# A change to a kernel

A Trainium2 kernel in raw Bass. Each change is traced through the code before it is run; then its result is given, and at the end why.

## The inputs

From the reference program:

~~~python
kernel_name = 'mk_lm_tower_d2_tok_ids512_r4_0eac89'
~~~

The reference program's inputs, by name, type and shape:

~~~text
x: int32 [8, 1024]
L0_tok_bin_embeddings: float32 [51, 128]
L0_tok_w1: float32 [1, 128]
L0_tok_b1: float32 [128]
L0_tok_w2: float32 [128, 128]
L0_tok_b2: float32 [128]
L0_attn_ln1_g: float32 [128]
L0_attn_ln1_b: float32 [128]
L0_attn_ln2_g: float32 [128]
L0_attn_ln2_b: float32 [128]
L0_attn_time_decay: float32 [128]
L0_attn_tm_q: float32 [1, 1, 128]
L0_attn_tm_k: float32 [1, 1, 128]
L0_attn_tm_v: float32 [1, 1, 128]
L0_attn_tm_g: float32 [1, 1, 128]
L0_attn_Wq: float32 [128, 128]
L0_attn_Wk: float32 [128, 128]
L0_attn_Wv: float32 [128, 128]
L0_attn_Wg: float32 [128, 128]
L0_attn_Wo: float32 [128, 128]
L0_attn_rms_scale: float32 [128]
L0_attn_W1: float32 [512, 128]
L0_attn_W2: float32 [128, 512]
L0_ffn_Wr: float32 [128, 8]
L0_ffn_W1: float32 [8, 128, 512]
L0_ffn_b1: float32 [8, 512]
L0_ffn_W2: float32 [8, 512, 128]
L0_ffn_b2: float32 [8, 128]
L1_attn_Lambda_re: float32 [128, 64]
L1_attn_Lambda_im: float32 [128, 64]
L1_attn_P: float32 [128, 64, 2]
L1_attn_B: float32 [128, 64, 2]
L1_attn_C: float32 [128, 64, 2]
L1_attn_D: float32 [128]
L1_attn_log_step: float32 [128]
L1_ffn_gate_w: float32 [4, 128]
L1_ffn_thr_w: float32 [1, 128]
L1_ffn_fc1_w: float32 [4, 128, 128]
L1_ffn_lora_A: float32 [4, 128, 16]
L1_ffn_lora_B: float32 [4, 16, 128]
L1_ffn_fc2_w: float32 [4, 128, 128]
~~~

## The kernel

This version passes the check below. Parts that the changes do not touch are left out, as marked.

~~~python
import numpy as np
import concourse.bass as bass
from concourse import mybir
from contextlib import ExitStack
F32 = mybir.dt.float32
I32 = mybir.dt.int32
U32 = mybir.dt.uint32
ALU = mybir.AluOpType
ACT = mybir.ActivationFunctionType
AX = mybir.AxisListType
P = 128
BATCH, SEQ, D = 8, 1024, 128
TILES = SEQ // P
NT = BATCH * TILES
TOK = BATCH * SEQ
HALF = 512
BINS = 51
class Steps:
    def __init__(self, eng, sem, i=0, per=0):
        self.eng, self.sem, self.base, self.per, self.n = eng, sem, i * per, per, 0
# ... lines 21 to 39 left out
    def sem(self, name):
        self.sems.append(self.nc.alloc_semaphore(f"{self.tag}_{name}"))
        return self.sems[-1]
# ... lines 43 to 63 left out
def guess_root(nc, act, dst, var, s_out, s_act, n):
    nc.scalar.activation(dst[:, :], var[:, :], ACT.Ln).then_inc(s_act, 1)
    act.wait_ge(s_act, n + 1)
    nc.scalar.activation(dst[:, :], dst[:, :], ACT.Exp, scale=-0.5).then_inc(s_out, 1)
# ... lines 68 to 81 left out
def row_stats(nc, k, stats, mean, rstd, tag):
    with ExitStack() as ctx:
        m = Mem(nc, ctx, tag, k["banks"])
        var, sq = m.sb("var", [P, NT]), m.sb("sq", [P, NT])
        s_dve, s_var, s_guess, s_act = m.sem("dve"), m.sem("var"), m.sem("guess"), m.sem("act")
        with nc.Block() as block:
            @block.vector
            def _(dve):
                st = Steps(dve, s_dve)
                merge_stats(nc, st, stats[:, :, :], mean[:, :], sq[:, :], var[:, :]).then_inc(s_var, 1)
                dve.wait_ge(s_guess, 1)
                refine_root(nc, st, rstd, var, sq)
            @block.scalar
            def _(act):
                nc.scalar.preload_act_table_set("natural_log_exp_and_others")
                act.wait_ge(s_var, 1)
                guess_root(nc, act, rstd, var, s_guess, s_act, 0)
# ... lines 99 to 161 left out
def embed_tokens(nc, w, k, H, stats):
    with ExitStack() as ctx:
# ... lines 164 to 186 left out
        s_in, s_f, s_w, s_wc = m.sem("in"), m.sem("float"), m.sem("weights"), m.sem("wcopied")
        s_tok = [m.sem(f"tok{c}") for c in range(4)]
        (s_relu, s_sim, s_sub, s_exp, s_prob, s_pT, s_pTc, s_emb, s_out) = (m.sem(n) for n in (
# ... lines 190 to 192 left out
        with nc.Block() as block:
            @block.sync
            def _(sp):
# ... lines 196 to 200 left out
                for c in range(4):
                    part = slice(TOK // 4 * c, TOK // 4 * c + TOK // 4)
                    sp.dma_start(tok[:, part], x[:, part].broadcast_to([P, TOK // 4])).then_inc(s_tok[c], 16)
            @block.tensor
            def _(pe):
# ... lines 206 to 225 left out
                def embed(g, u):
                    pe.wait_ge(s_pTc, g + 1)
                    after(pe, s_out, g - 1)
# ... lines 229 to 242 left out
            def _(act):
                def relu(g, u):
                    after(act, s_sim, g - 1)
                    nc.scalar.activation(hT[u][:, :], tok[:, bass.ds(g * HALF, HALF)], ACT.Relu, bias=k["b1"], scale=w1[:, 0:1]).then_inc(s_relu, 1)
                def exponent(g, u):
                    act.wait_ge(s_sub, g + 1)
                    nc.scalar.activation(prob[u][:, :, 1:BINS], ex[u][:, :, 1:BINS], ACT.Exp).then_inc(s_exp, 1)
# ... lines 250 to 252 left out
                def keep(g, u):
                    act.wait_ge(s_emb, g + 1)
                    nc.scalar.copy(H[:, bass.ds(g * 4, 4), :], pe_[u][:, :].rearrange("p (s d) -> p s d", s=4)).then_inc(s_out, 1)
# ... lines 256 to 273 left out
            def _(dve):
# ... lines 275 to 306 left out
                def take_stats(g):
                    dve.wait_ge(s_out, g + 1)
# ... lines 309 to 334 left out
NEAR = LEVELS[-1]
# ... lines 336 to 347 left out
def double_stats(nc, k, stats, mean, rstd, rstd2):
    with ExitStack() as ctx:
        m = Mem(nc, ctx, "dst", k["banks"])
        var, sq, var2 = (m.sb(n, [P, NT]) for n in ("var", "sq", "var2"))
        s_dve, s_var, s_out = m.sem("dve"), m.sem("var"), m.sem("guess")
        s_act = m.sem("act")
        TT, TS = nc.vector.tensor_tensor, nc.vector.tensor_scalar
        with nc.Block() as block:
            @block.vector
            def _(dve):
# ... lines 358 to 366 left out
                dve.wait_ge(s_out, 1)
# ... lines 368 to 371 left out
                dve.wait_ge(s_out, 2)
# ... lines 373 to 375 left out
            def _(act):
                for j, dst in enumerate((rstd, rstd2)):
                    act.wait_ge(s_var, j + 1)
                    guess_root(nc, act, dst, var2, s_out, s_act, j)
def attention(nc, w, k, H, X2, mean, rstd, stats):
    with ExitStack() as ctx:
# ... lines 382 to 405 left out
        up, down = m.sb("up", [P, P + 1]), m.sb("down", [P, P + 1])
# ... lines 407 to 415 left out
        S = {n: m.sem(n) for n in (
            "in lam ready shift xn res turned hs diff mix proj projc xvc ss ssv root rms rb qn exp "
            "v vT g vc01 vc23 vc4 kt u Zs rzb nearp nearc vsb vTsb gsb vcsb ktsb qk kend kc qc qin near1 near23 um state rz rg "
            "scoreA scoreB maskA maskB maskC av att wo x2 dveM dveO dveC dveF").split()}
# ... lines 420 to 426 left out
        with nc.Block() as block:
            @block.sync
            def _(sp):
                for dst, src in ((see, "c_see"), (heads, "c_heads"), (pick, "c_pick"), (up, "c_up"), (down, "c_down")):
# ... lines 431 to 464 left out
            def _(act):
                def new_tokens(b, first):
                    if not first:
                        act.wait_ge(S["turned"], 2 * b)
                    for t in range(TILES):
                        n = b * TILES + t
                        ins = nc.scalar.activation(xn[:, t, :], H[:, n, :], ACT.Identity, bias=shift2[:, bass.ds(n, 1)], scale=rstd2[:, bass.ds(n, 1)])
                    ins.then_inc(S["xn"], 1)
                def residual(b):
                    for t in range(TILES):
                        n = b * TILES + t
                        ins = nc.scalar.activation(X2[:, n, :], H[:, n, :], ACT.Identity, bias=shift[:, bass.ds(n, 1)], scale=rstd[:, bass.ds(n, 1)])
                    ins.then_inc(S["res"], 1)
                def keep_turned(b):
                    for j in range(2):
                        act.wait_ge(S["turned"], 2 * b + j + 1)
                        nc.scalar.activation(hs[:, 1 + HALF * j:1 + HALF * j + HALF], PS[:, 4 + j, :], ACT.Identity,
                                             bias=k["ln1_b"], scale=k["ln1_g"]).then_inc(S["hs"], 1)
# ... lines 483 to 496 left out
                def exponential(b, j):
                    a = (q, kk)[j]
                    act.wait_ge(S["qn"], 4 * b + 2 * j + 2)
                    nc.scalar.activation(a[:, :], a[:, :], ACT.Exp, scale=k["rms"]).then_inc(S["exp"], 1)
                def operands(b, first, last):
# ... lines 502 to 510 left out
                    nc.scalar.activation(rg[:, :], two_banks(0), ACT.Tanh, scale=0.5).then_inc(S["gsb"], 1)
# ... lines 512 to 542 left out
                nc.scalar.activation(lnl[:, 1:2], lnl[:, 0:1], ACT.Exp).then_inc(S["lam"], 1)
                act.wait_ge(S["lam"], 3)
                act.wait_ge(S["in"], 80)
                nc.scalar.activation(pw[:, :], up[:, :], ACT.Exp, scale=lnl[:, 0:1])
                nc.scalar.activation(rpw[:, :], down[:, :], ACT.Exp, scale=lnl[:, 0:1]).then_inc(S["lam"], 1)
# ... lines 548 to 565 left out
            def _(pe):
# ... lines 567 to 609 left out
                def operands(b, first, last):
# ... lines 611 to 616 left out
                    for name, b0, Wn, x_ in (("vT", 6, "Wv", 2), ("g", 0, "Wg", 3)):
                        if name == "vT":
                            pe.wait_ge(S["qn"], 4 * b + 4)
                        elif not first:
# ... lines 621 to 693 left out
                def core(b, first, last):
                    pe.wait_ge(S["kc"], b + 1)
                    pe.wait_ge(S["qc"], b + 1)
                    for k_ in range(KS):
                        if k_ % 2:
                            pe.wait_ge(S["maskC"], KS // 2 * b + k_ // 2 + 1)
                        for name, hs_ in (("A", (0, 1)), ("B", (2, 3))):
                            if k_ and k_ % 2 == 0:
                                pe.wait_ge(S["mask" + name], KS // 2 * b + k_ // 2)
                            elif k_ == 0 and name == "B":
                                pe.wait_ge(S["um"], b + 1)
                            elif k_ == 0 and not last:
# ... lines 706 to 746 left out
            def _(dve):
                TT, TS, STT = nc.vector.tensor_tensor, nc.vector.tensor_scalar, nc.vector.scalar_tensor_tensor
                def mixed(b, j):
                    STT(out=xm[j][:, :], in0=dk[:, :], scalar=(k["tm_q"], k["tm_k"], k["tm_v"], k["tm_g"])[j], in1=hs[:, 0:SEQ],
# ... lines 751 to 781 left out
                pair = lambda d: STT(out=blocks_out(d), in0=blocks(q[:, :])[:, :, d:NEAR], scalar=pw[:, d:d + 1],
# ... lines 783 to 786 left out
                def operands(b, first, last):
# ... lines 788 to 792 left out
                    pair(1).then_inc(S["near1"], 1)
# ... lines 794 to 796 left out
                    pair(2)
                    pair(3).then_inc(S["near23"], 1)
# ... lines 799 to 817 left out
                    for n in range(1, TILES - 1):
                        ins = STT(out=state[:, n + 1, :], in0=state[:, n, :], scalar=pw[:, P:P + 1], in1=state[:, n + 1, :], op0=ALU.mult, op1=ALU.add)
# ... lines 820 to 833 left out
                def gate(b):
                    dve.wait_ge(S["rzb"], b + 1)
                    dve.wait_ge(S["gsb"], b + 1)
                    STT(out=rg[:, :], in0=rg[:, :], scalar=1.0, in1=two_banks(6), op0=ALU.add, op1=ALU.mult).then_inc(S["rg"], 1)
# ... lines 838 to 868 left out
                STT(out=shift[:, :], in0=mean[:, :], scalar=-1.0, in1=rstd[:, :], op0=ALU.mult, op1=ALU.mult)
                STT(out=shift2[:, :], in0=mean[:, :], scalar=-1.0, in1=rstd2[:, :], op0=ALU.mult, op1=ALU.mult).then_inc(S["shift"], 1)
# ... lines 871 to 895 left out
EXPERTS, FF, CAP = 8, 512, 1024
NBLK = CAP // P
ROW = P + EXPERTS
def mlp(nc, w, k, H, X2, mean, rstd, stats, acc, load_next, next_loads):
    with ExitStack() as ctx:
# ... lines 901 to 907 left out
        s_xn, s_turned, s_h, s_up, s_gelu, s_down, s_out = (m.sem(n) for n in ("xn", "turned", "h", "up", "gelu", "down", "out"))
# ... lines 909 to 914 left out
        with nc.Block() as block:
            @block.sync
            def _(sp):
                load_next(sp, s_next)
                for g, u, first, last, lead in pairs(sp, G):
                    sp.wait_ge(s_out, g + 1)
# ... lines 921 to 925 left out
            def _(dve):
# ... lines 927 to 933 left out
                def add(g, u):
# ... lines 935 to 938 left out
                    nc.vector.tensor_tensor(H[:, c, :], H[:, c, :], po[u][:, :, :], ALU.add).then_inc(s_out, 1)
                    dve.wait_ge(s_out, g + 1)
# ... lines 941 to 951 left out
            def _(act):
                def keep_turned(g, u):
                    act.wait_ge(s_turned, g + 1)
                    nc.scalar.activation(hT[u][:, :], pt[:, :], ACT.Identity, bias=k["ln2_b"], scale=k["ln2_g"]).then_inc(s_h, 1)
# ... lines 956 to 963 left out
            def _(pe):
# ... lines 965 to 975 left out
                def down(g, u):
                    pe.wait_ge(s_gelu, 4 * g + 4)
                    after(pe, s_out, g - 1)
                    for t in range(4):
                        for f in range(4):
                            ins = nc.tensor.matmul(po[u][:, t, :], hid[u][:, f, P * t:P * t + P], k["W2T"][:, f, :],
                                                   start=(f == 0), stop=(f == 3), skip_group_check=True)
                    ins.then_inc(s_down, 1)
                turn(0, 0)
                for g, u, first, last, lead in pairs(pe, G):
# ... lines 986 to 988 left out
                    if not first:
                        down(g - 1, 1 - u)
                down(G - 1, 1)
def moe_tables():
    n = np.arange(P)
    same = (n[:, None] % EXPERTS == n[None, :] % EXPERTS).astype(np.float32)
    ahead = same * (n[:, None] // EXPERTS < n[None, :] // EXPERTS)
# ... lines 996 to 1002 left out
def route_buffers(m):
    return {"lists": m.sb("lists", [P, EXPERTS, NBLK], U32), "part16": m.sb("part16", [P, EXPERTS, NT], BF16),
            "blk16": m.sb("blk16", [P, EXPERTS, NT], BF16), "iota16": m.sb("iota16", [P, P, SPAN], BF16),
            "iota8": m.sb("iota8", [P, NBLK, NT], BF16), "ids16": m.sb("ids16", [P, NT], BF16), "ids": m.sb("ids", [P, 2 * NT]),
            "b1": m.sb("b1", [P, EXPERTS * 4])}
def moe_logits(nc, w, k, H, mean, rstd, rows, rt, ssm):
    with ExitStack() as ctx:
        m = Mem(nc, ctx, "rl", k["banks"])
        XN = 4
        Wr, iota = m.sb("Wr", [P, EXPERTS]), m.sb("iota", [P, P])
        Wsel = m.sb("Wsel", [P, 4, 4 * EXPERTS])
        b1r = m.sb("b1r", [EXPERTS * 4, P])
# ... lines 1015 to 1024 left out
        with nc.Block() as block:
# ... lines 1026 to 1037 left out
            def _(dve):
# ... lines 1039 to 1050 left out
                for j in range(4):
                    ins = nc.vector.tensor_copy(Wsel[:, j, EXPERTS * j:EXPERTS * j + EXPERTS], Wr[:, :])
# ... lines 1053 to 1058 left out
                nc.vector.tensor_copy(rt["b1"][:, :], pb1[:, 0:EXPERTS * 4])
# ... lines 1060 to 1070 left out
                nc.scalar.copy(rt["iota8"][:, :, :], spread(iota[:, 0:NBLK], NT))
                nc.scalar.copy(rt["ids16"][:, :], rt["ids"][:, 0:NT])
            @block.tensor
            def _(pe):
                def turn(g):
                    pe.wait_ge(s_xn, g + 1)
                    after(pe, s_xT, g - 1)
                    for t in range(4):
                        ins = nc.tensor.transpose(pt[g % 2][:, P * t:P * t + P], xn[g % XN][:, t, :], k["ident"][:, :])
                    ins.then_inc(s_turned, 1)
                def logits(g):
                    pe.wait_ge(s_xT, g + 1)
                    quadrant = slice(4 * EXPERTS * (g // 4), 4 * EXPERTS * (g // 4) + 4 * EXPERTS)
                    nc.tensor.matmul(pl[quadrant, :], Wsel[:, g % 4, :], xT[g % 2][:, :], start=(g % 4 == 0), stop=(g % 4 == 3)).then_inc(s_lg, 1)
                turn(0)
                pe.wait_ge(s_wsel, 2)
                pe.wait_ge(s_in, 64)
                nc.tensor.transpose(pb1[:, 0:EXPERTS * 4], b1r[:, :], k["ident"][0:EXPERTS * 4, 0:EXPERTS * 4]).then_inc(s_b1, 1)
                for g in range(GROUPS):
                    if g + 1 < GROUPS:
                        turn(g + 1)
                    logits(g)
                aside_pe(pe)
def moe_select(nc, w, k, rows, rt, ssm, HX, LM):
    with ExitStack() as ctx:
        m = Mem(nc, ctx, "rs", k["banks"])
# ... lines 1097 to 1102 stand in the diff
        mask, eq, scan = m.sb("mask", [P, HALF]), m.sb("eq", [P, HALF]), m.sb("scan", [P, HALF])
        posi, parti = m.sb("posi", [P, EXPERTS, NT], I32), m.sb("parti", [P, EXPERTS, NT], I32)
        blki = m.sb("blki", [P, EXPERTS, NT], I32)
        one = lambda n, dt=F32: m.sb(n, [P, 1], dt)
        mx, mxb, rsum, inv, cnt, clt, ceq, lim, off1 = (one(n) for n in "mx mxb rsum inv cnt clt ceq lim off1".split())
        mx8, mxr = m.sb("mx8", [1, EXPERTS]), m.sb("mxr", [1, P // EXPERTS, EXPERTS])
        cand, bit, take = one("cand", I32), one("bit", I32), one("take", I32)
        ROUNDS = 32
        bits = m.sb("bits", [P, ROUNDS + 2], I32)
        pl, pa, pt, pc = m.ps(), m.ps(), m.ps(), m.ps()
        ps = [m.ps((P, LQ, 64)) for u in range(4)]
        two = lambda n: [m.sem(f"{n}{u}") for u in range(2)]
# ... lines 1115 to 1121 stand in the diff
        TT, TS, STT = nc.vector.tensor_tensor, nc.vector.tensor_scalar, nc.vector.scalar_tensor_tensor
        ITERS = MODES // 4
        by_tile = lambda t: t.rearrange("p (c g e) -> p g c e", c=4, e=EXPERTS)
        with nc.Block() as block:
            @block.sync
            def _(sp):
                sp.dma_start(same[:, :], w["c_same"]).then_inc(s_in, 16)
                sp.dma_start(ahead[:, :], w["c_ahead"]).then_inc(s_in, 16)
                sp.wait_ge(s_prob, 1)
                sp.dma_start(rows_v[:, :, P:ROW], prob[:, :, :]).then_inc(s_in, 16)
                sp.wait_ge(s_in, 48)
            @block.tensor
            def _(pe):
                pe.wait_ge(s_dve, 1)
                nc.tensor.transpose(pa[0:1, 0:P], mx[:, :], k["ident"][:, :]).then_inc(s_pe, 1)
                pe.wait_ge(s_dve, 3)
                nc.tensor.matmul(pa[:, P:P + 4], mxr[:, :, :].rearrange("p a b -> p (a b)"), k["ones"][0:1, 0:4],
                                 start=True, stop=True).then_inc(s_pe, 1)
                pe.wait_ge(s_in, 32)
                pe.wait_ge(s_act, 1)
                nc.tensor.matmul(pa[:, 0:1], same[:, :], rsum[:, :], start=True, stop=True).then_inc(s_pe, 1)
                pe.wait_ge(s_dve, 7)
                for c in range(4):
# ... lines 1145 to 1151 stand in the diff
                                               start=True, stop=True, skip_group_check=True)
                    ins.then_inc(s_S[u], 1)
                def count(r):
                    pe.wait_ge(s_cnt, r + 1)
                    nc.tensor.matmul(pc[:, 0:1], same[:, :], cnt[:, :], start=True, stop=True).then_inc(s_mask, 1)
                for i in passes(pe, ITERS):
                    for v in range(2):
                        count(2 * i + v)
                        sums(i, 2 * v)
                        sums(i, 2 * v + 1)
                pe.wait_ge(s_dve2, 2)
                nc.tensor.matmul(pa[:, 0:1], same[:, :], clt[:, :], start=True, stop=False)
                nc.tensor.matmul(pa[:, 0:1], ahead[:, :], ceq[:, :], start=False, stop=True).then_inc(s_pe2, 1)
                pe.wait_ge(s_dve2, 7)
                nc.tensor.matmul(pa[:, 0:1], ahead[:, :], scan[:, HALF - 1:HALF], start=True, stop=True).then_inc(s_pe2, 1)
                pe.wait_ge(s_dve2, 9)
                for c in range(4):
                    ins = nc.tensor.transpose(pt[:, P * c:P * c + P], eq[:, P * c:P * c + P], k["ident"][:, :])
                ins.then_inc(s_pe2, 1)
            @block.scalar
            def _(act):
                nc.scalar.preload_act_table_set("natural_log_exp_and_others")
                act.wait_ge(s_dve, 5)
                nc.scalar.activation(expo[:, :], below[:, :], ACT.Exp, scale=-1.0, accum_out=rsum[:, :]).then_inc(s_act, 1)
                def keep_sums(i):
                    for u in (2, 3):
                        act.wait_ge(s_S[u], i + 1)
                        nc.scalar.copy(SS[:, :, i * 4 + u, :], ps[u][:, :, :]).then_inc(s_Sc[u], 1)
                for i in passes(act, ITERS):
                    first = isinstance(i, int)
# ... lines 1182 to 1201 stand in the diff
            @block.vector
            def _(dve):
                st = Steps(dve, s_dve)
                st.link(nc.vector.tensor_reduce(mx[:, :], pl[:, :], AX.X, ALU.max))
                for r in range(ROUNDS + 2):
                    nc.vector.memset(bits[:, r:r + 1], 1 << (ROUNDS - 1 - r) if 0 < r < ROUNDS else 0)
                nc.vector.memset(cand[:, :], 0)
                dve.wait_ge(s_pe, 1)
                st.link(nc.vector.tensor_reduce(mx8[:, :], pa[0:1, 0:P].rearrange("p (g e) -> p e g", e=EXPERTS), AX.X, ALU.max))
                st.link(nc.vector.tensor_copy(mxr[:, :, :], mx8[:, :].unsqueeze(1).broadcast_to([1, P // EXPERTS, EXPERTS])))
                dve.wait_ge(s_pe, 2)
                st.link(nc.vector.tensor_copy(mxb[:, :], pa[:, P:P + 1]))
                st.link(TS(below[:, :], pl[:, :], -1.0, mxb[:, 0:1], ALU.mult, ALU.add))
                def share():
                    dve.wait_ge(s_pe, 3)
                    st.link(nc.vector.reciprocal(inv[:, :], pa[:, 0:1]))
                    st.link(TS(expo[:, :], expo[:, :], inv[:, 0:1], None, ALU.mult))
                def test(r):
                    nc.vector.tensor_scalar(junk[:, :], below[:, :], cand[:, :].bitcast(F32), None, ALU.is_lt, ALU.add,
                                            accum_out=cnt[:, :]).then_inc(s_cnt, 1)
                    nc.vector.tensor_tensor(take[:, :], cand[:, :], bits[:, bass.ds(r + 1, 1)], ALU.bitwise_or)
                def decide(s2, r):
                    dve.wait_ge(s_mask, r + 1)
                    s2.link(STT(out=bit[:, :], in0=pc[:, 0:1], scalar=float(CAP), in1=bits[:, bass.ds(r, 1)], op0=ALU.is_ge, op1=ALU.mult))
                    s2.link(TT(cand[:, :], take[:, :], bit[:, :], ALU.bitwise_xor))
                share()
                for i in passes(dve, ITERS):
                    s5, s2 = Steps(dve, s_dve5, i, 2), Steps(dve, s_dve3, i, 4)
                    for v in range(2):
                        pair = (2 * v, 2 * v + 1)
                        r = 2 * i + v
                        test(r)
                        dve.wait_ge(s_guess[v], i + 1)
# ... lines 1235 to 1242 stand in the diff
                                nc.vector.tensor_copy(SS[:, :, i * 4 + u, :], ps[u][:, :, :]).then_inc(s_Sc[u], 1)
                        decide(s2, r)
                    s5.close()
                    s2.close()
                T = cand[:, :].bitcast(F32)
                s6 = Steps(dve, s_dve2)
                s6.link(TS(mask[:, :], below[:, :], T, None, ALU.is_lt, ALU.add, accum_out=clt[:, :]))
                s6.link(TS(eq[:, :], below[:, :], T, None, ALU.is_equal, ALU.add, accum_out=ceq[:, :]))
                s6.link(nc.vector.tensor_tensor_scan(scan[:, :], k["ones"][:, 0:1].broadcast_to([P, HALF]), eq[:, :], 0.0, ALU.mult, ALU.add))
                dve.wait_ge(s_pe2, 1)
                s6.link(TS(lim[:, :], pa[:, 0:1], -1.0, float(CAP), ALU.mult, ALU.add))
                s6.link(STT(out=eq[:, :], in0=scan[:, :], scalar=lim[:, 0:1], in1=eq[:, :], op0=ALU.is_le, op1=ALU.mult))
                s6.link(TT(mask[:, :], mask[:, :], eq[:, :], ALU.add))
                s6.link(nc.vector.tensor_tensor_scan(scan[:, :], k["ones"][:, 0:1].broadcast_to([P, HALF]), mask[:, :], 0.0, ALU.mult, ALU.add))
                TS(junk[:, :], mask[:, :], -65536.0, 65535.0, ALU.mult, ALU.add)
                dve.wait_ge(s_pe2, 2)
                s6.link(nc.vector.tensor_copy(off1[:, :], pa[:, 0:1]))
                s6.link(STT(out=eq[:, :], in0=scan[:, :], scalar=off1[:, 0:1], in1=junk[:, :], op0=ALU.add, op1=ALU.add))
                dve.wait_ge(s_pe2, 3)
                for e in range(EXPERTS):
                    ins = nc.vector.tensor_copy(posi[:, e, :].rearrange("p (g c) -> p g c", c=4), by_tile(pt[:, :])[:, :, :, e])
                s6.link(ins)
                TS(parti[:, :, :], posi[:, :, :], P - 1, None, ALU.bitwise_and)
                s6.link(TS(blki[:, :, :], posi[:, :, :], 7, None, ALU.logical_shift_right))
                nc.vector.tensor_copy(rt["part16"][:, :, :], parti[:, :, :])
# ... lines 1268 to 1275 left out
def moe_experts(nc, w, k, rows, acc, rt, y, s_scatter, ssm, HX, LM, fwds, Kt, odd, KA, KB, dc, H, stats, done, outer):
# ... lines 1277 to 1281 left out
    with ExitStack() as ctx:
        m = Mem(nc, ctx, "ex", k["banks"])
        two = lambda n: [m.sem(f"{n}{u}") for u in range(2)]
# ... lines 1285 to 1297 left out
        s_w, s_gather = two("w"), two("gather")
        s_turned, s_selT, s_up, s_gelu, s_down, s_out, s_wt, s_b2 = (m.sem(n) for n in (
            "turned", "selT", "up", "gelu", "down", "out", "wt", "b2"))
        s_oneb, s_rhs, s_onep, s_oused, s_half, s_list, s_blk = (m.sem(n) for n in ("oneb", "rhs", "onep", "oused", "half", "list", "blk"))
        W1_d, W2_d = w["L0_ffn_W1"], w["L0_ffn_W2"]
        combine = ssm_combine(nc, ssm, HX, LM, m, done["k"])
        folds = [hid[0][:, :, :].rearrange("p f (a x) -> p (f a) x", a=2)[:, j, :] for j in range(8)] + \
                [selT[0][:, 2 * P * j:2 * P * j + 2 * P] for j in range(2)]
        spectrum_pe, spectrum_act, spectrum_fold, spectrum_keep = ssm_spectrum(
            nc, ssm, Kt, odd, waves, fwds, KA, KB, dc, m, dict(zip(FOLDS, folds)), pt[0], pt[1], pf + [pid], done)
# ... lines 1308 to 1311 left out
        PARTS = (1, 1, 1, 2, 4, 4, 3, 0)
        AHEAD = 3
        with nc.Block() as block:
            @block.sync
            def _(sp):
                for e in range(EXPERTS):
# ... lines 1318 to 1324 left out
                for u in range(2):
                    sp.wait_ge(s_w[u], 48 * EXPERTS // 2)
                sp.wait_ge(s_oused, CH * EXPERTS)
                for s, n in enumerate(("kcos", "ksin")):
                    sp.dma_start(waves[:, s, :, :], w["c_" + n]).then_inc(done["waves"], 16)
                sp.wait_ge(done["k"], 2)
                sp.dma_start(fwds, w["c_fwd"]).then_inc(done["fwd"], 16)
                sp.wait_ge(s_scatter[1], ADDS * EXPERTS // 2)
# ... lines 1333 to 1337 left out
            def _(pool):
# ... lines 1339 to 1345 left out
                for e in range(EXPERTS):
                    if e + 2 < EXPERTS:
# ... lines 1348 to 1350 left out
                    pool.wait_ge(s_out, 2 * e + 2)
                    add_rows(nc, pool, e, acc, lists, y, s_scatter)
            @block.vector
            def _(dve):
                def places(e):
                    u = e % 2
                    after(dve, s_oused, CH * (e - 1))
                    nc.vector.tensor_tensor(rhs[u][:, NBLK:2 * NBLK, :], iota8[:, :, :], blk16[:, e, :].unsqueeze(1).broadcast_to([P, NBLK, NT]),
                                            ALU.is_equal).then_inc(s_oneb, 1)
                    for c in range(CH):
                        after(dve, s_oused, CH * (e - 1) + c + 1)
                        nc.vector.tensor_tensor(onep[c], iota16[:, :, :], part16[:, e, SPAN * c:SPAN * c + SPAN].unsqueeze(1).broadcast_to([P, P, SPAN]),
                                                ALU.is_equal).then_inc(s_onep, 1)
                        if c == 0:
                            dve.wait_ge(s_oneb, e + 1)
                            nc.vector.tensor_tensor(rhs[u][:, 0:NBLK, :], rhs[u][:, NBLK:2 * NBLK, :], ids16[:, :].unsqueeze(1).broadcast_to([P, NBLK, NT]),
                                                    ALU.mult).then_inc(s_blk, 1)
                            dve.wait_ge(s_blk, e + 1)
                            nc.vector.tensor_scalar(rhs[u][:, NBLK:2 * NBLK, :], rhs[u][:, NBLK:2 * NBLK, :], ids[:, NT:NT + 1], None, ALU.mult).then_inc(s_rhs, 1)
                def take_list(e):
                    dve.wait_ge(s_oused, CH * e + CH)
                    nc.vector.tensor_copy(half_id[:, :], pid[:, 0:2 * NBLK]).then_inc(s_half, 1)
                    dve.wait_ge(s_half, e + 1)
                    nc.vector.scalar_tensor_tensor(out=lists[:, e, :], in0=half_id[:, 0:NBLK], scalar=float(P), in1=half_id[:, NBLK:2 * NBLK],
                                                   op0=ALU.mult, op1=ALU.add).then_inc(s_list, 1)
                def weights(e):
                    dve.wait_ge(s_gather[e % 2], (e // 2 + 1) * ADDS)
                    nc.vector.tensor_copy(wt[e % 2][:, :], sel[e % 2][:, :, P + e]).then_inc(s_wt, 1)
                places(0)
                for u in range(2):
                    ins = nc.vector.memset(b2[u][:, :], 0.0)
                ins.then_inc(s_b2, 1)
                for e in range(AHEAD):
                    take_list(e)
                    places(e + 1)
                weights(0)
                part = 0
# ... lines 1388 to 1404 stand in the diff
                        dve.wait_ge(s_down, 2 * e + h + 1)
                        for t in range(4):
# ... lines 1407 to 1412 stand in the diff
                        nc.vector.bn_stats(stats[:, n, :], H[:, n, :])
                stk = spectrum_fold(dve)
                chunk_stats(0)
                chunk_stats(1)
                spectrum_keep(dve, stk)
                chunk_stats(2)
                chunk_stats(3)
            @block.scalar
            def _(act):
                def keep_turned(e):
                    for h in range(2):
                        act.wait_ge(s_turned, 2 * e + h + 1)
                        nc.scalar.copy(selT[h][:, :], pt[h][:, :]).then_inc(s_selT, 1)
                keep_turned(0)
                for e in range(EXPERTS):
                    for h in range(2):
                        for f in range(4):
                            j = 8 * e + 4 * h + f
                            act.wait_ge(s_up, j + 1)
                            nc.scalar.activation(hid[h][:, f, :], pf[j % 3][:, :], ACT.Gelu, bias=b1[:, 4 * e + f:4 * e + f + 1]).then_inc(s_gelu, 1)
                    if e + 1 < EXPERTS:
                        keep_turned(e + 1)
                nc.scalar.preload_act_table_set("natural_log_exp_and_others")
                spectrum_act(act)
            @block.tensor
            def _(pe):
# ... lines 1439 to 1452 left out
                        for t in range(4):
                            ins = nc.tensor.transpose(pt[h][:, P * t:P * t + P], sel[e % 2][:, 4 * h + t, 0:P], k["ident"][:, :])
                        ins.then_inc(s_turned, 1)
                def up(e):
                    u = e % 2
                    pe.wait_ge(s_w[u], 48 * (e // 2 + 1))
                    for h in range(2):
                        pe.wait_ge(s_selT, 2 * e + h + 1)
                        for f in range(4):
                            j = 8 * e + 4 * h + f
                            after(pe, s_gelu, j - 2)
                            nc.tensor.matmul(pf[j % 3][:, :], W1[u][:, P * f:P * f + P], selT[h][:, :], start=True, stop=True).then_inc(s_up, 1)
                def down(e):
                    u = e % 2
                    for h in range(2):
                        pe.wait_ge(s_gelu, 8 * e + 4 * h + 4)
                        after(pe, s_out, 2 * e + h - 1)
                        for t in range(4):
                            for f in range(4):
                                nc.tensor.matmul(po[h][:, t, :], hid[h][:, f, P * t:P * t + P], W2[u][:, f, :],
                                                 start=(f == 0), stop=False, skip_group_check=True)
                            ins = nc.tensor.matmul(po[h][:, t, :], k["row0"][:, :], b2[u][:, :], start=False, stop=True, skip_group_check=True)
                        ins.then_inc(s_down, 1)
                for e in range(AHEAD):
                    find(e)
# ... lines 1478 to 1488 stand in the diff
    return m.sb("raw", [P, 6, P]), m.sb("Ar", [P, FEXP, LORA])
FFN_LOADS = 16 * (FEXP + 4)
def load_ffn_inputs(sp, w, raw, Ar, s_in):
    for e in range(FEXP):
        sp.dma_start(raw[:, e, :], w["L1_ffn_fc2_w"][e]).then_inc(s_in, 16)
    sp.dma_start(raw[0:FEXP * LORA, 4, :], w["L1_ffn_lora_B"].rearrange("e r o -> (e r) o")).then_inc(s_in, 16)
    sp.dma_start(raw[0:FEXP, 5, :], w["L1_ffn_gate_w"]).then_inc(s_in, 16)
    sp.dma_start(raw[FEXP:FEXP + 1, 5, :], w["L1_ffn_thr_w"]).then_inc(s_in, 16)
    sp.dma_start(Ar[:, :, :], w["L1_ffn_lora_A"].rearrange("e h r -> h e r")).then_inc(s_in, 16)
def ffn(nc, w, k, H, mean, rstd, out, raw, Ar):
    with ExitStack() as ctx:
        m = Mem(nc, ctx, "ff", k["banks"])
        two = lambda n: [m.sem(f"{n}{u}") for u in range(2)]
        ER = FEXP * SLOT
        gw = m.sb("gw", [P, P])
        A, BT, fc2T = m.sb("A", [P, FEXP, SLOT]), m.sb("BT", [P, FEXP, SLOT]), m.sb("fc2T", [P, FEXP, P])
        M = m.sb("M", [ER, D])
        xn = [m.sb(f"xn{u}", [P, 4, P]) for u in range(2)]
        xT = [m.sb(f"xT{u}", [P, HALF]) for u in range(2)]
        hid = [m.sb(f"hid{u}", [P, FEXP, HALF]) for u in range(2)]
        lg = [m.sb(f"lg{u}", [P, 4, 8]) for u in range(2)]
        ex = [m.sb(f"ex{u}", [P, 4, FEXP]) for u in range(2)]
        sg = [m.sb(f"sg{u}", [P, 4]) for u in range(2)]
        t4 = [m.sb(f"t4{u}", [P, 4]) for u in range(2)]
        wide = [m.sb(f"wide{u}", [P, 4, ER]) for u in range(2)]
# ... lines 1514 to 1521 left out
        s_store = two("store")
# ... lines 1523 to 1548 left out
        with nc.Block() as block:
            @block.vector
            def _(dve):
# ... lines 1552 to 1565 left out
                def weigh(g, u):
                    st = Steps(dve, s_dve2, g, 8)
                    TT, TS = nc.vector.tensor_tensor, nc.vector.tensor_scalar
# ... lines 1569 to 1613 left out
            def _(act):
# ... lines 1615 to 1621 left out
                def exponent(g, u):
                    act.wait_ge(s_gatec, g + 1)
                    after(act, s_wide, g - 1)
                    nc.scalar.activation(ex[u][:, :, :], lg[u][:, :, 0:FEXP], ACT.Exp)
                    nc.scalar.activation(sg[u][:, :], lg[u][:, :, FEXP:FEXP + 1].rearrange("p a b -> p (a b)"), ACT.Tanh, scale=0.5).then_inc(s_exp, 1)
# ... lines 1627 to 1768 left out
def ssm_weights(nc, k, b, m, bank_a, bank_b):
# ... lines 1770 to 1777 left out
    TT, MUL = nc.vector.tensor_tensor, ALU.mult
# ... lines 1779 to 1793 left out
    def on_act(act):
        act.wait_ge(s_dve, 1)
        nc.scalar.activation(rsT[:, :], rsT[:, :], ACT.Exp).then_inc(s_act, 1)
    def on_dve_first(dve):
        st = Steps(dve, s_dve)
# ... lines 1799 to 1811 left out
        st.link(nc.vector.scalar_tensor_tensor(out=mi[:, :], in0=lr[:, :], scalar=2.0, in1=li[:, :], op0=MUL, op1=MUL))
# ... lines 1813 to 1843 left out
def ssm_combine(nc, b, HX, LM, m, s_k):
# ... lines 1845 to 1848 left out
    KP = [LM[:, u, :, :].rearrange("p (a b) (c d) -> p a b c d", a=2, c=4) for u in range(2)]
    tmp = [LM[:, 2 + j // 4, j % 4, :].rearrange("p (u a b) -> p u a b", u=2, a=2) for j in range(8)]
    TT, MUL = nc.vector.tensor_tensor, ALU.mult
    STT = nc.vector.scalar_tensor_tensor
# ... lines 1853 to 1863 left out
    def combine(dve, st, v, part):
        pair = [(u, 2 * v + u) for u in range(2)]
        if part == 0:
            for u, q in pair:
                sums = lambda kk: SS[:, q, :, :].rearrange("p n (a s) -> p (n a) s", a=2)[:, :, 8 * kk:8 * kk + 8]
                STT(out=A[u], in0=sums(0), scalar=T2(q), in1=sums(1), op0=MUL, op1=ALU.add)
                ins = STT(out=B[u], in0=sums(2), scalar=T2(q), in1=sums(3), op0=MUL, op1=ALU.add)
            st.link(ins)
        if part in (1, 2):
            u, q = pair[part - 1]
            pick = lambda X, c: X[u].rearrange("p h (v c) -> p v c h", c=2)[:, :, c, :]
            STT(out=KP[u][:, 0, 0], in0=pick(B, 1), scalar=NT_(q), in1=pick(A, 0), op0=MUL, op1=ALU.add)
            STT(out=KP[u][:, 0, 1], in0=pick(B, 0), scalar=T(q), in1=pick(A, 1), op0=MUL, op1=ALU.add)
            STT(out=KP[u][:, 1, 0], in0=pick(B, 1), scalar=T(q), in1=pick(A, 0), op0=MUL, op1=ALU.add)
            st.link(STT(out=KP[u][:, 1, 1], in0=pick(B, 0), scalar=NT_(q), in1=pick(A, 1), op0=MUL, op1=ALU.add))
        if part == 3:
# ... lines 1880 to 1886 left out
        if part == 4:
# ... lines 1888 to 1893 left out
        if part == 5:
# ... lines 1895 to 1897 left out
        if part == 6:
# ... lines 1899 to 1902 left out
        if part == 7:
# ... lines 1904 to 1911 left out
            for u, q in pair:
                out = lambda c: PQ[:, q, c, :].rearrange("p (a n) -> p a n", a=2)
                STT(out=out(0), in0=unpair(a0[:, u, 1, :]), scalar=NT_(q), in1=unpair(a0[:, u, 0, :]), op0=MUL, op1=ALU.add)
                ins = STT(out=out(1), in0=unpair(a0[:, u, 0, :]), scalar=T(q), in1=unpair(a0[:, u, 1, :]), op0=MUL, op1=ALU.add)
            ins.then_inc(s_k, 1)
            dve.wait_ge(s_k, v + 1)
    return combine
FOLDS = "s02 d02 s13 d13 f0 f4 r1 n1 r3 n3".split()
def split_rows(nc, Y, x, nb, st):
    TT, STT, MUL, ADD, SUB = nc.vector.tensor_tensor, nc.vector.scalar_tensor_tensor, ALU.mult, ALU.add, ALU.subtract
# ... lines 1922 to 1924 left out
    TT(y["s13"], x(1), x(3), ADD)
    st.link(TT(y["d13"], x(1), x(3), SUB))
    TT(y["f0"], y["s02"], y["s13"], ADD)
    TT(y["f4"], y["s02"], y["s13"], SUB)
    STT(out=y["r1"], in0=y["d13"], scalar=C8, in1=x(0), op0=MUL, op1=ADD)
    STT(out=y["r3"], in0=y["d13"], scalar=-C8, in1=x(0), op0=MUL, op1=ADD)
    STT(out=y["n1"], in0=y["s13"], scalar=C8, in1=x(2), op0=MUL, op1=ADD)
    return STT(out=y["n3"], in0=y["s13"], scalar=C8, in1=x(2), op0=MUL, op1=SUB)
def forward_parts(nc, at, fwd, Y, c, dst, nb):
    inputs = {0: ("f0", None), 1: ("f4", None), 2: ("r1", "n1"), 3: ("r1", "n1"), 4: ("d02", "d13"), 5: ("d02", "d13"),
              6: ("r3", "n3"), 7: ("r3", "n3")}
    a, b = inputs[c]
    terms = [(0, a), (1, b)] if b else [(0, a)]
    for part in range(2):
        n = 0
        for h in range(2):
            for j, name in terms:
                ins = nc.tensor.matmul(dst(part), fwd(at[c, h] + part + j), Y[name][:, h * nb * P:(h + 1) * nb * P],
                                       start=(n == 0), stop=(n == 2 * len(terms) - 1), skip_group_check=True)
                n += 1
    return ins
def ssm_spectrum(nc, b, Kt, odd, waves, fwds, KA, KB, dc, m, Y, pc, pd, pz, done):
    Drow, alt, PQ, p512 = (b[n] for n in ("Drow", "alt", "PQ", "p512"))
    at, NM = matrix_at()
    fwd = lambda n: fwds[:, n, :]
    spectrum_part = lambda c, part: pz[2 * part + c // 4][:, P * (c % 4):P * (c % 4) + P]
# ... lines 1951 to 1956 stand in the diff
                dst = (pc, pd)[v][:, c]
                for q in (2 * v, 2 * v + 1):
                    nc.tensor.matmul(dst, waves[:, 0, q, c], PQ[:, q, 0, :], start=(q == 2 * v), stop=False, skip_group_check=True)
                    ins = nc.tensor.matmul(dst, waves[:, 1, q, c], PQ[:, q, 1, :], start=False, stop=(q == 3), skip_group_check=True)
                if v == 0:
                    nc.tensor.matmul(dst, alt[:, :], p512[:, :], start=False, stop=True, skip_group_check=True)
        ins.then_inc(s_pe, 1)
        pe.wait_ge(done["fwd"], 16)
        pe.wait_ge(s_kf, 1)
        for c in range(NF):
            ins = forward_parts(nc, at, fwd, Y, c, lambda p_: spectrum_part(c, p_), 1)
        ins.then_inc(s_f, 1)
    def on_act(act):
        act.wait_ge(s_f, 1)
        for c in range(NF):
            for j in range(2 if c else 1):
                ins = nc.scalar.copy(KA[:, c, j, :], spectrum_part(c, 0))
        ins.then_inc(s_ka, 1)
    def fold(dve):
        st = Steps(dve, s_dve)
        st.link(nc.vector.memset(dc[:, :], 1.0))
        st.link(nc.vector.memset(dc[0:1, :], 0.0))
        dve.wait_ge(s_pe, 1)
        st.link(nc.vector.tensor_copy(odd, pd[:, :]))
        TT = nc.vector.tensor_tensor
        TT(Kt[:, 0:4, :].rearrange("p a b -> p (a b)"), pc[:, :], odd, ALU.add)
# ... lines 1983 to 1995 left out
def ssm_convolve(nc, w, k, H, X2, mean, rstd, KA, KB, stats, fwds, load_next, next_loads):
    with ExitStack() as ctx:
# ... lines 1998 to 2016 left out
        TT, MUL, ADD, SUB = nc.vector.tensor_tensor, ALU.mult, ALU.add, ALU.subtract
        STT = nc.vector.scalar_tensor_tensor
# ... lines 2019 to 2021 left out
        with nc.Block() as block:
# ... lines 2023 to 2029 left out
            def _(pe):
                def back(i):
                    pe.wait_ge(s_prod, NF * i + NF)
                    for j, (cs_, kind) in enumerate(results):
                        if j >= 4:
                            pe.wait_ge(s_zc, 8 * i + j - 3)
                        elif not isinstance(i, int):
# ... lines 2037 to 2045 left out
                def spectrum(i):
                    pe.wait_ge(s_y, i + 1)
                    for c in range(NF):
                        if c >= 4:
                            pe.wait_ge(s_used, NF * i + c - 3)
                        elif not isinstance(i, int):
# ... lines 2052 to 2077 left out
            def _(dve):
# ... lines 2079 to 2091 left out
                def products(i, c):
# ... lines 2093 to 2095 left out
                    elif not isinstance(i, int):
# ... lines 2097 to 2101 left out
                def outputs(i, part, s3):
# ... lines 2103 to 2105 left out
                    if part == 0:
# ... lines 2107 to 2109 left out
                    if part == 1:
# ... lines 2111 to 2113 left out
                    if part == 2:
# ... lines 2115 to 2119 left out
                    if part == 3:
# ... lines 2121 to 2124 left out
                    if part == 4:
# ... lines 2126 to 2129 left out
                    if part == 5:
                        STT(out=y2, in0=r3, scalar=C8, in1=y2, op0=MUL, op1=ADD)
                        s3.link(STT(out=y6, in0=i3, scalar=-C8, in1=y6, op0=MUL, op1=ADD))
                    if part in (6, 7):
                        for j in (0, 1) if part == 6 else (2, 3):
# ... lines 2135 to 2138 left out
                        if part == 7:
# ... lines 2140 to 2157 left out
def tower(nc, w, out):
# ... lines 2159 to 2161 left out
    with ExitStack() as ctx:
        m = Mem(nc, ctx, "all")
        k = constants(nc, m)
        HX = m.sb("HX", [P, 2 * NT, D])
# ... lines 2166 to 2173 left out
        LM = m.sb("LM", [P, 4, 4, HALF])
        flat = LM[:, :, :, :].rearrange("p a b c -> p (a b c)")
# ... lines 2176 to 2181 left out
        with ExitStack() as ctx2:
# ... lines 2183 to 2192 left out
            moe_select(nc, w, k, rows, rt, ssm, HX, LM)
            fin = Mem(nc, ctx2, "fin")
            done = {n: fin.sem(n) for n in ("k", "waves", "fwd")}
            moe_experts(nc, w, k, rows, acc, rt, y, s_scatter, ssm, HX, LM, fwds, Kt, odd, KA, KB, dc, H, stats, done, ctx2)
# ... lines 2197 to 2216 left out
~~~

## The check

Each version is built for the chip and then run in the instruction-level simulator with its race detector on. The run must end, and the outputs must be finite and agree with the reference within bounds. A version can fail by a data race, a semaphore race, a deadlock, NaN or inf, wrong values, a read of memory that it has not written, or a refusal by the build. The simulator fills memory that was never written with NaN and refuses most reads of bytes that still belong to an earlier tile.

## Change 1, to the kernel above

~~~diff
--- before.py
+++ after.py
@@ -1097,6 +1097,7 @@
         mr, q2, W2, tau2 = (ssm[n] for n in ("mr", "q2", "W2", "tau2"))
         SS = HX[:, :, :].rearrange("p a b -> p (a b)").rearrange("p (q i s) -> p q i s", q=LQ, i=64)
         sqr, guess, R = ([LM[:, j, u, :] for u in range(4)] for j in range(3))
+        sqr2, guess2, R2 = ([LM[:, j, 2 * v:2 * v + 2, :].rearrange("p u t -> p (u t)") for v in range(2)] for j in range(3))
         same, ahead = m.sb("same", [P, P]), m.sb("ahead", [P, P])
         below, expo, junk = m.sb("below", [P, HALF]), m.sb("expo", [P, HALF]), m.sb("junk", [P, HALF])
         prob = m.sb("prob", [P, NT, EXPERTS])
@@ -1115,7 +1116,7 @@
         s_in, s_pe, s_dve, s_act, s_probT, s_prob, s_dve2, s_pe2, s_pos = (m.sem(n) for n in (
             "in", "pe", "dve", "act", "probT", "prob", "dve2", "pe2", "pos"))
         s_cnt, s_mask, s_cand, s_dve3 = m.sem("cnt"), m.sem("mask"), m.sem("cand"), m.sem("dve3")
-        s_guess, s_R = two("guess"), [m.sem(f"R{u}") for u in range(4)]
+        s_guess, s_R = two("guess"), two("R")
         s_S, s_Sc = ([m.sem(f"{n}{u}") for u in range(4)] for n in ("S", "Sc"))
         s_act2, s_dve5 = m.sem("act2"), m.sem("dve5")
         rows_v = rows.rearrange("(n p) c -> p n c", p=P)
@@ -1145,7 +1146,7 @@
                     ins = nc.tensor.transpose(pt[:, P * c:P * c + P], expo[:, P * c:P * c + P], k["ident"][:, :])
                 ins.then_inc(s_probT, 1)
                 def sums(i, u):
-                    pe.wait_ge(s_R[u], i + 1)
+                    pe.wait_ge(s_R[u // 2], i + 1)
                     pe.wait_ge(s_Sc[u], i)
                     for q in range(LQ):
                         ins = nc.tensor.matmul(ps[u][:, q, :], R[u][:, P * q:P * q + P], W2[:, i * 4 + u, :, :].rearrange("p a b -> p (a b)"),
@@ -1182,20 +1183,18 @@
                     st = Steps(act, s_act2, i, 4)
                     for v in range(2):
                         pair = (2 * v, 2 * v + 1)
+                        act.wait_ge(s_R[v], i)
                         for u in pair:
-                            act.wait_ge(s_R[u], i)
                             ins = nc.scalar.activation(sqr[u], tau2[:, :], ACT.Square, bias=mr[:, bass.ds(i * 4 + u, 1)])
                         st.link(ins)
                         for u in pair:
                             ins = nc.scalar.activation(guess[u], sqr[u], ACT.Ln, bias=q2[:, bass.ds(i * 4 + u, 1)])
                         st.link(ins)
-                        for u in pair:
-                            ins = nc.scalar.activation(guess[u], guess[u], ACT.Exp, scale=-1.0)
-                        ins.then_inc(s_guess[v], 1)
+                        nc.scalar.activation(guess2[v], guess2[v], ACT.Exp, scale=-1.0).then_inc(s_guess[v], 1)
                         if v == 0 and first:
                             act.wait_ge(s_probT, 1)
                             nc.scalar.copy(prob[:, :, :].rearrange("p (g c) e -> p g c e", c=4), by_tile(pt[:, :])).then_inc(s_prob, 1)
-                        elif v == 0:
+                        elif v == 1 and not first:
                             keep_sums(i - 1)
                     st.close()
                 keep_sums(ITERS - 1)
@@ -1235,8 +1234,7 @@
                         for u in pair:
                             ins = STT(out=sqr[u], in0=sqr[u], scalar=q2[:, bass.ds(i * 4 + u, 1)], in1=guess[u], op0=ALU.add, op1=ALU.mult)
                         s5.link(ins)
-                        for u in pair:
-                            STT(out=R[u], in0=sqr[u], scalar=-2.0, in1=guess[u], op0=ALU.add, op1=ALU.mult).then_inc(s_R[u], 1)
+                        STT(out=R2[v], in0=sqr2[v], scalar=-2.0, in1=guess2[v], op0=ALU.add, op1=ALU.mult).then_inc(s_R[v], 1)
                         if v:
                             for u in (0, 1):
                                 dve.wait_ge(s_S[u], i + 1)
@@ -1388,17 +1386,6 @@
                 st = Steps(dve, m.sem("combine"))
                 for e in range(EXPERTS):
                     u = e % 2
-                    if e + AHEAD < EXPERTS:
-                        take_list(e + AHEAD)
-                    if e + AHEAD + 1 < EXPERTS:
-                        places(e + AHEAD + 1)
-                    for j in range(PARTS[e]):
-                        combine(dve, st, part // 8, part % 8)
-                        part += 1
-                    if e + 1 < EXPERTS:
-                        if e:
-                            dve.wait_ge(s_out, 2 * e)
-                        weights(e + 1)
                     dve.wait_ge(s_wt, e + 1)
                     after(dve, s_scatter[u], ADDS * (e // 2))
                     for h in range(2):
@@ -1407,6 +1394,17 @@
                             c = 4 * h + t
                             ins = nc.vector.tensor_scalar(y[u][:, c, :], po[h][:, t, :], wt[u][:, c:c + 1], None, ALU.mult)
                         ins.then_inc(s_out, 1)
+                    if e + AHEAD < EXPERTS:
+                        take_list(e + AHEAD)
+                    if e + AHEAD + 1 < EXPERTS:
+                        places(e + AHEAD + 1)
+                    if e + 1 < EXPERTS:
+                        if e:
+                            dve.wait_ge(s_out, 2 * e)
+                        weights(e + 1)
+                    for j in range(PARTS[e]):
+                        combine(dve, st, part // 8, part % 8)
+                        part += 1
                 def chunk_stats(c):
                     dve.wait_ge(s_H[c], 16)
                     for n in range(per * c, per * c + per):
@@ -1478,11 +1476,11 @@
                 turn(0)
                 for e in range(EXPERTS):
                     up(e)
+                    down(e)
                     if e + AHEAD < EXPERTS:
                         find(e + AHEAD)
                     if e + 1 < EXPERTS:
                         turn(e + 1)
-                    down(e)
                 spectrum_pe(pe)
 LORA, FEXP, SLOT = 16, 4, 32
 def ffn_inputs(m):
@@ -1951,6 +1949,7 @@
     s_pe, s_dve, s_kf, s_f, s_ka = (m.sem(n) for n in ("spe", "sdve", "kf", "f", "ka"))
     def on_pe(pe):
         pe.wait_ge(done["waves"], 32)
+        pe.wait_ge(done["k"], 2)
         for v in range(2):
             for t in range(4):
                 c = slice(P * t, P * t + P)
~~~

### Trace

1. Hunks in order.
 - (a) `sqr2, guess2, R2`: views of `LM[:, j, 2v:2v+2, :]`, flattened to [128, 1024].
 - (b) `s_R` goes from four semaphores to two.
 - (c) PE `sums` waits on `s_R[u // 2]`.
 - (d) ACT: one `s_R[v]` wait per pair, one 1024-wide Exp, and `keep_sums(i - 1)` moves from the head of the v=1 work to its end.
 - (e) DVE: one STT writes `R2[v]` with one increment.
 - (f) experts DVE loop: the `po` to `y` products go first, then `take_list`, `places`, `weights`, `combine`.
 - (g) PE: `down(e)` goes ahead of `find(e + AHEAD)` and `turn(e + 1)`.
 - (h) `spectrum_pe` gains `pe.wait_ge(done["k"], 2)`.

2. Shapes of the new views. LM is [128, 4, 4, 512], so slots 2v and 2v+1 are adjacent and flatten to 1024 elements. `guess2[0]` covers exactly `guess[0]` and `guess[1]`; `R2[1]` covers `R[2]` and `R[3]`. The operands of both merged instructions are fp32 in SBUF, and their scalars are the constants -2.0 and -1.0, common to the pair. The per-mode scalars `q2` and `mr` remain in per-u instructions. Merging is arithmetically the same.

3. `s_R` counts. DVE adds 1 to `s_R[v]` per trip. At i=0 ACT waits for 0 and PE for 1. At i=7 ACT waits for 7, the increment of trip 6, and PE for 8. At i=15 the values are 15 and 16. The one increment covers both halves because it belongs to the one instruction that writes both.

4. Link counts. `Steps(act, s_act2, i, 4)` still gets two links for each v: after the Squares and after the Lns. `Steps(dve, s_dve5, i, 2)` still gets one for each v, after the `sqr` STTs. Exp on `guess2[v]` follows `st.link(ins)` on the second Ln, and ACT is strict FIFO, so both Lns are covered. The same holds for `sqr2` before the `R2` STT.

5. Does ACT overwrite `sqr` or `guess` too early? Their last reader in trip i-1 is the `R2` STT, whose completion makes `s_R[v]` equal i. `act.wait_ge(s_R[v], i)` stands before both Squares and the Lns. Safe.

6. Does DVE overwrite `R[2]`, `R[3]` while PE still reads them for trip i-1? Formerly `keep_sums(i-1)` waited for `s_S[2]`, `s_S[3]` ahead of the v=1 guess, so `s_guess[1]` carried that order. After the move it no longer does.
 Another path must exist. In trip i, DVE runs `decide(s2, 2i)` at v=0, with `dve.wait_ge(s_mask, r + 1)`, that is 2i+1. That increment is on the `count(2i)` matmul, which PE issues after `sums(i-1, 3)`. The Trainium skill, in "TensorE: Matmul & The Clock Gate", states that matmuls start and complete in program order. At i=1: `s_mask` reaching 3 means `sums(0,2)` and `sums(0,3)` have completed, and `R2[1]` is written only later. The hazard is ordered by `decide`. For v=0, DVE itself waited for `s_S[0]` and `s_S[1]` at the end of the previous trip.

7. Can the later `keep_sums` deadlock? PE in trip i reaches `sums(i, 2)` and needs `s_Sc[2] >= i`. ACT provides it after `s_guess[1]`, which needs only `s_R[1] >= i` (DVE trip i-1), and after `s_S[2] >= i` (PE trip i-1). DVE at v=1 needs `s_guess[1]`, already given, then `s_S[0]`, `s_S[1]` at i+1, which precede `sums(i,2)`. `count(2i+1)` needs `test(2i+1)`, issued before any of those waits. No cycle. Trip 0 skips `keep_sums`; `keep_sums(ITERS - 1)` after the loop takes trip 15. Each bank `ps[2]`, `ps[3]` is rewritten only after its `s_Sc`.

8. Experts, first trips. The DVE prologue does places 0 to 3, lists 0 to 2 and weights 0. PE does find 0 to 2, turn 0, up 0, down 0. DVE trip 0 has `s_wt` = 1 and waits for `s_down` 1 and 2: served. PE then runs `find(3)`, using places 3 from the prologue. DVE `take_list(3)` waits for find 3, then places 4; `weights(1)` waits for gather 1, which depends on list 1 from the prologue. PE turn 1, up 1; `down(1)` for h=0 waits for `s_out` 1. Served.

9. Middle trip e=3. PE: up 3, down 3, find 6. Places 6 came in DVE trip 2, after `take_list(5)`, which needed find 5 of PE trip 2. DVE trip 3 takes list 6 and makes places 7. Last trip e=7: `weights(7)` ran in trip 6, and no find, turn or part remains. PARTS sums to 16, so every `combine` part still runs, the last in trip 6. All cross-engine edges point backwards.

10. Buffer reuse after hunk (g). `selT[h]` is rewritten by ACT after `s_turned` of e+1, which follows `up(e)` on PE. `hid[h]` is rewritten after `s_up` of e+1, and `up(e+1)` follows `down(e)`. `po[h]` is guarded by `after(pe, s_out, 2 * e + h - 1)`. `pt[h]` is rewritten by turn e+1 after `up(e)` waited for `s_selT`. `wt[(e+1)%2]` is rewritten after `s_out` 2e, which covers the products of e-1.

11. Could pool refill `sel[u]` with gather e+2 too early? In the old order `s_out` 2e implied that weights(e) and turn(e) were done; in the new order it does not. Pool's lines before that gather are left out, so whether `s_wt` and `s_turned` are waited for there cannot be read. `s_wt` and `s_turned` themselves keep their meaning. This stays open.

12. PQ. Formerly the parts of trip 6 preceded the trip-6 products, so `s_out` reaching 14 ordered PQ before the spectrum matmuls. Moved behind the products, they lose that. Hunk (h) adds the wait for `done["k"]` 2, incremented on the final STT of part 7 at v=1. VectorE is strict FIFO, so all PQ writes are covered. `s_k` does not depend on `spectrum_pe`, so no cycle. The SP wait before loading `fwds` is the same `s_k` value, met no earlier than before in DVE order.

13. Fold targets `hid[0]`, `selT[0]`: DVE waited for `s_down` 16 in trip 7, which covers `down(7)` and, earlier on PE, `up(7)`. Then `s_pe` follows as before.

14. Weighing. Of the orders that the moves break, R[2..3] reuse and PQ reads are restored by `dve.wait_ge(s_mask, r + 1)` and by the added `done["k"]` wait. The riskiest new access is the `R2[1]` write, closed by the `s_mask` wait. The remaining risk is the unprinted pool waits, where a race would come first. The forecast is a pass.

Verdict before the run: it passes the check (chance of passing: 87 in 100).

### Result

The version passed the check. It also gave the right result on a Trainium2 chip.

## Why change 1 passed

A near version failed with a data race:

~~~text
RaceCondition: Single-core race (core 0)
READ(moe_PQ) without proper synchronization with prior op WRITE(moe_PQ) which is DVE instruction #1541, but this READ is only synchronized with DVE instructions through #1525.
[cut]
~~~

From that version to this one:

~~~diff
--- before.py
+++ after.py
@@ -1950,4 +1950,5 @@
     def on_pe(pe):
         pe.wait_ge(done["waves"], 32)
+        pe.wait_ge(done["k"], 2)
         for v in range(2):
             for t in range(4):
~~~

The place most likely to break is the read of `PQ` in `spectrum_pe`. DVE writes `PQ` in part 7 of `combine`, whose last part (v=1) runs in trip 6, since `PARTS` sums to 16 by then. The change moves those parts behind the trip-6 products. `down(7)` on PE waits for `s_out` 13 and then 14, and in the new order those increments come before the last `PQ` writes, so nothing PE has seen covers them. `done["waves"]` counts only DMAs, whose printed waits involve `s_w` and `s_oused`, not `combine`.

The added `pe.wait_ge(done["k"], 2)` closes this: `ins.then_inc(s_k, 1)` sits on the last `PQ` STT of each v, so 2 means both halves are written. The Trainium skill, in its PSUM page, calls the VectorE queue strict FIFO.

The near version lacks only that line. Its message names a READ of `moe_PQ` against the write by DVE instruction #1541, with synchronization only through #1525, which fits the `s_out` wait. The pair is likely the `PQ[:, q, ...]` matmuls against part 7's STTs; the message names no PE instruction. In the kernel before the change, the trip-6 parts preceded the trip-6 products, so `s_out` protected the read. The deciding rule comes from the message: a read must be synchronized with its producing write.

The trace in hindsight. The forecast was right. Step 12 decided it: it found that `s_out` no longer orders `PQ` and that `done["k"]` 2 does, which is the fault the near version shows. The recount agrees: `PARTS` gives 16 parts, the last three in trip 6, and `down(7)` waits for 13 and 14. Step 6's path for `R2[1]` also recounts: `s_mask` reaching 3 at i=1 follows `sums(0,3)` on PE. Step 11 rested on left-out pool lines; the pass settles for the simulator that refilling `sel` is ordered. The right result on the chip agrees but proves no order.

To carry over. When work is moved behind an instruction whose semaphore a later consumer already awaits, list every buffer that wait covered by queue order alone, and check that each is still ordered, for instance by a wait that covers its last read or write.
